# A change to a kernel

A Trainium2 kernel in raw Bass. Each change is traced through the code before it is run; then its result is given, and at the end why.

## The inputs

The reference program's inputs, by name, type and shape:

~~~text
x: float32 [128, 32, 256]
ctx_1024: float32 [128, 257, 256]
L0_xattn_Wq: float32 [256, 256]
L0_xattn_bq: float32 [256]
L0_xattn_Wk: float32 [256, 256]
L0_xattn_bk: float32 [256]
L0_xattn_Wv: float32 [256, 256]
L0_xattn_bv: float32 [256]
L0_xattn_Wo: float32 [256, 256]
L0_xattn_bo: float32 [256]
L0_attn_w_Q: float32 [256, 256]
L0_attn_w_K: float32 [256, 256]
L0_attn_w_V: float32 [256, 256]
L0_ffn_router_w: float32 [8, 256]
L0_ffn_w_gate: float32 [8, 512, 256]
L0_ffn_w_up: float32 [8, 512, 256]
L0_ffn_w_down: float32 [8, 256, 512]
L1_xattn_Wq: float32 [256, 256]
L1_xattn_Wo: float32 [256, 256]
L1_attn_W_qkv: float32 [256, 3072]
L1_attn_W_out: float32 [1024, 256]
L1_ffn_weight: float32 [256, 256]
~~~

## The kernel

This version passes the check below. Parts that the changes do not touch are left out, as marked.

~~~python
from contextlib import ExitStack
import numpy as np
import concourse.bass as bass
from concourse import mybir
F32 = mybir.dt.float32
F32R = mybir.dt.float32r
BF16 = mybir.dt.bfloat16
U32 = mybir.dt.uint32
I32 = mybir.dt.int32
ALU = mybir.AluOpType
ACT = mybir.ActivationFunctionType
AX_X = mybir.AxisListType.X
P = 128
B, T, D = 128, 32, 256
S = 257
S_EVEN = S + 1
KD = D // P
H = 16
BPG = P // T
# ... lines 20 to 22 left out
SP = SB * 32
# ... lines 24 to 27 left out
HG = 4
# ... lines 29 to 41 left out
BIT_UNITS = [range(g, g + GPS) for g in range(0, LAST, GPS)] + [range(g, g + 1) for g in range(LAST, G)]
LN_EPS = 1e-5
NEG_INF = -1e9
TABLES = {"ident": P, "pair_scale": 2, "causal": T, "cos": T, "sin": T, "ones": P, "below": P,
          "minus_half": GPS, "count": P, "from_end": 1}
# ... lines 47 to 52 left out
    def __init__(self, nc, stack, name, events, by=1):
        self.sem, self.name, self.by = stack.enter_context(nc.semaphore(name)), name, by
# ... lines 55 to 57 left out
    def at(self, *event):
        assert self.events[self.raised] == event, (self.name, self.events[self.raised], event)
        self.raised += 1
        return self.sem, self.by
class Engine:
    def __init__(self, do):
        self.do, self.seen = do, {}
    def wait_ge(self, count, *event):
        value = count.value[event]
        if self.seen.get(count.name, 0) < value:
            self.do.wait_ge(count.sem, value)
            self.seen[count.name] = value
# ... lines 70 to 75 left out
        before, self.emptied[slot] = self.emptied[slot], (count, *event)
# ... lines 77 to 91 left out
class Signals:
    def __init__(self, nc, stack):
        def count(name, events, by=1):
            return Count(nc, stack, name, events, by)
        def cross(*ranges, tags=CROSS):
            return grid(tags, *ranges)
# ... lines 98 to 104 stand in the diff
                           ("s1", ("qkv0", "qkv1", "qkv2", "out"))):
            for n in names:
                self.w_in[tag, n] = count(f"w_in_{tag}_{n}", [(i,) for i in range(pieces_of(tag, n))], 16)
        pieces = [(tag, n, i) for tag, n in self.w_in if n not in ("o", "router") and tag != "s0" for i in range(pieces_of(tag, n))]
        self.w_lo = count("w_lo", [piece for piece in pieces if piece[:2] not in POOL_SPLIT])
        self.gate_lo = count("gate_lo", grid(range(N_SPLIT)) + [piece for piece in pieces if piece[:2] in POOL_SPLIT])
        later = [n for n, piece in enumerate(pieces) if piece[0] != "x0"][0]
# ... lines 112 to 115 left out
        self.pad = count("pad", [("x0",), ("bq",), ("x1",)])
        self.ctx_in = [count(f"ctx_in{i}", cross(b[i::BPG]), 16) for i in range(BPG)]
        self.ctx_hi, self.ctx_lo = count("ctx_hi", cross(b)), count("ctx_lo", cross(b))
# ... lines 119 to 133 left out
        half = range(F1 // 512)
        self.s_v = count("s_v", grid(("s1",), g, half))
# ... lines 136 to 160 left out
        self.y_in, self.y_scaled, self.y_half, self.y_added, self.y_first = count("y_in", [(i, *piece) for i in s for piece in y_pieces(i)], 16), count("y_scaled", grid(s[1:], range(2))), count("y_half", grid(s[1:])), count("y_added", grid(s[1:])), count("y_first", grid(range(2)))
# ... lines 162 to 199 left out
class Weight(Split):
# ... lines 201 to 207 left out
    def load(self, sp):
        for i, stage in enumerate(self.stages):
            sp.do.dma_start(stage[:, 0:self.columns], self.dram[:, i * self.columns:(i + 1) * self.columns]).then_inc(
                *self.s.w_in[self.tag, self.name].at(i))
    def split_hi(self, act, *some):
        for i, stage in enumerate(self.stages):
            if some and i not in some:
                continue
            c = slice(i * self.columns, (i + 1) * self.columns)
            act.wait_ge(self.s.w_in[self.tag, self.name], len(self.stages) - 1)
            act.do.activation(self.hi[:, c], stage[:, 0:self.columns], ACT.Copy).then_inc(*self.s.w_hi.at(self.tag, self.name, i))
    def split_lo(self, engine, *some):
        for i, stage in enumerate(self.stages):
            if some and i not in some:
                continue
            c = slice(i * self.columns, (i + 1) * self.columns)
            engine.wait_ge(self.s.w_in[self.tag, self.name], len(self.stages) - 1)
            engine.wait_ge(self.s.w_hi, self.tag, self.name, i)
            engine.do.tensor_tensor(self.lo[:, c], stage[:, 0:self.columns], self.hi[:, c].bitcast(F32), ALU.subtract).then_inc(
                *self.lo_done.at(self.tag, self.name, i))
# ... lines 228 to 233 left out
class LayerNorm:
    def __init__(self, nc, stack, s, tag, X, consts, dest, buffers=1, on_act=False, tiles=None, held=1):
        self.s, self.tag, self.X, self.consts, self.dest, self.held = s, tag, X, consts, dest, held
# ... lines 237 to 249 left out
    def take_stats(self, dve, i, j):
# ... lines 251 to 254 left out
        if j == GPS - 1:
# ... lines 256 to 259 left out
            if self.on_act:
                dve.do.tensor_scalar(self.minus_mean[:, own], self.mv[:, own, 0], -1.0, None, ALU.mult).then_inc(*c.mean.at(tag, i))
    def root(self, pool, i):
        c, tag, own = self.c, self.tag, self.own(i)
        pool.wait_ge(c.var, tag, i)
        if self.on_act and i >= self.held:
            pool.wait_ge(c.xn, tag, i - self.held)
        pool.do.tensor_tensor(self.rstd[:, own], self.var[:, own], self.consts["minus_half"][:, :], ALU.pow).then_inc(*c.rstd.at(tag, i))
        if self.on_act:
            pool.wait_ge(c.rstd, tag, i)
            pool.wait_ge(c.mean, tag, i)
            pool.do.tensor_tensor(self.shift[:, own], self.minus_mean[:, own], self.rstd[:, own], ALU.mult).then_inc(*c.shift.at(tag, i))
    def scale(self, dve, i):
        c, tag, first = self.c, self.tag, self.own(i).start
# ... lines 274 to 281 left out
    def scale_on_act(self, act, i, some=range(GPS)):
        c, tag, first = self.c, self.tag, self.own(i).start
# ... lines 284 to 299 left out
    def turn(self, pe, i, k, ring):
        bank, emptied = ring.take(("xT", i, k), self.s.xT_lo, self.tag, i, k)
        self.turn_to(pe, i, k, bank, emptied)
    def at(self, t, i, k):
        return t[:, k, :] if t.shape[2] == GPS * P else t[:, k, i * GPS * P:(i + 1) * GPS * P]
# ... lines 305 to 308 left out
    def keep_lo(self, dve, i, k, ring, dest=None):
        dest = dest or self.dest
        dve.wait_ge(self.c.T, self.tag, i, k)
        dve.wait_ge(self.s.xT_hi, self.tag, i, k)
        dve.do.tensor_tensor(self.at(dest.lo, i, k), ring["xT", i, k][:, :], self.at(dest.hi, i, k).bitcast(F32),
                             ALU.subtract).then_inc(*self.s.xT_lo.at(self.tag, i, k))
# ... lines 315 to 317 left out
class Gates:
# ... lines 319 to 329 left out
    def load(self, sp, p):
        e, k = divmod(p, 2 * KD)
        if p:
            sp.wait_ge(self.s.gate_left, p - 1, "lo")
        sp.do.dma_start(self.whole[:, :], self.experts[e][:, k * HID:(k + 1) * HID]).then_inc(*self.s.gate_in.at(p))
    def split_hi(self, act, p):
        act.wait_ge(self.s.gate_in, p)
        if p:
            act.wait_ge(self.s.gate_left, p - 1, "lo")
        act.do.activation(self.hi[:, :], self.whole[:, :], ACT.Copy).then_inc(*self.s.w_hi.at("gate", p))
    def split_lo(self, pool, p):
        pool.wait_ge(self.s.w_hi, "gate", p)
        pool.do.tensor_tensor(self.whole[:, :].bitcast(F32R), self.whole[:, :], self.hi[:, :].bitcast(F32), ALU.subtract).then_inc(
            *self.s.gate_lo.at(p))
    def leave(self, sp, p):
        e, k = divmod(p, 2 * KD)
        at = (KD * e + k % KD) * HID
# ... lines 347 to 357 left out
class Ready:
# ... lines 359 to 364 left out
        tile = nc.alloc_sbuf_tensor_at("ready", [P, 2 * ctx], F32, offset=region)
# ... lines 366 to 372 left out
        self.ln = LayerNorm(nc, None, s, "s0", X, consts, None, 0, on_act=True, tiles=small, held=SG - 1)
# ... lines 374 to 376 left out
    def load(self, sp, names):
        for n in names:
            sp.do.dma_start(self.w[n], self.mats[n]).then_inc(*self.s.w_in["s0", n].at(0))
    def turn(self, pe, k, banks):
        bank, emptied = banks.take(("ready", k), self.s.t_xT, 0, k)
        self.ln.turn_to(pe, 0, k, bank, emptied)
    def keep_turned(self, act, k, banks):
        act.wait_ge(self.ln.c.T, "s0", 0, k)
        act.do.activation(self.xT[:, k, :], banks["ready", k][:, :], ACT.Copy).then_inc(*self.s.t_xT.at(0, k))
class Opening:
    EARLY = 3
# ... lines 388 to 403 left out
        stack.enter_context(nc.sbuf_tensor("opening", [P, self.size], F32))
# ... lines 405 to 407 left out
        self.ln = LayerNorm(nc, stack, s, "s1", X, consts, self.xT, on_act=True)
# ... lines 409 to 415 left out
    def load(self, sp, s, X, x_left, w, ctx, y_out):
        sp.wait_ge(s.up_ps, N_TILES - 1)
        sp.do.dma_start(X[:, 0:GPS, :], x_left[:, 0:GPS, :]).then_inc(*s.y_in.at(0, "x", 0, GPS))
        sp.do.dma_start(self.w_in[:, :], w.rearrange("p a b -> p (a b)")).then_inc(*s.w_in["x1", "q"].at(0))
        for b in range(self.EARLY):
            sp.do.dma_start(self.ctx_in[0][:, b, :, :], ctx[0][:, b, :, :]).then_inc(*s.ctx_in[b % BPG].at("x1", b))
        for n in range(3):
            sp.wait_ge(s.y_left[n], max(t for t in range(N_TILES) if t % 3 == n))
        for n in range(2):
            sp.do.dma_start(self.y_in[:, n, :, :], y_out.rearrange("(n i g p) d -> n i p g d", n=2, i=SG, p=P)[n, 0]).then_inc(
                *s.y_in.at(0, n, 0, GPS))
class CrossAttention:
    def __init__(self, nc, stack, s, tag, X, ctx, consts, mats, biases, first, share=None, y_out=None, x_left=None, gates=None, opening=None, ready=None):
        self.s, self.tag, self.X, self.ctx, self.consts, self.biases, self.first = s, tag, X, ctx, consts, biases, first
        self.share, self.y_out, self.x_left, self.gates = share, y_out, x_left, gates
# ... lines 431 to 436 left out
        self.opening, self.ready = opening, ready
        self.xT = opening.xT if opening else split("xT", [P, KD, GPS * P])
        self.ln = LayerNorm(nc, stack, s, tag, X, consts, self.xT, on_act=bool(opening))
# ... lines 440 to 451 left out
        self.v_is_k = "v" not in mats
        self.matrices = [n for n in "kvq" if n in mats]
        self.lag = 3 if self.v_is_k else 2
        self.of_ctx, self.of_x = (["q"], []) if self.v_is_k else (["k", "v"], ["q"])
        self.w = {n: Weight(nc, stack, s, tag, n, mats[n], [opening.w_in if opening else sb(f"w_in_{n}", [P, KD * D])])
                  for n in self.matrices}
        self.warm = sb("warm", [P, 1])
        self.w.setdefault("k", self.w["q"])
        self.w_out, self.w_out_dram = sb("w_o", [P, HG, D]), mats["o"]
        self.bq = sb("bq", [P, KD, 2]) if biases else None
        self.v_out = [nc.dram_tensor(f"v_out{i}_{tag}", (P, HG * SB * (XD + 1)), F32, kind="Internal").ap()
                      for i in range(4)] if self.v_is_k else None
        self.y_in = opening.y_in if opening else None
        self.ps = opening.ps if opening else stack.enter_context(nc.psum_tensor(f"ps_score_{tag}", [P, HG, 512], F32))
        self.banks = Ring([stack.enter_context(nc.psum_tensor(f"ps_{i}_{tag}", [P, 512], F32)) for i in range(3)])
        self.ps_v = stack.enter_context(nc.psum_tensor(f"ps_v_{tag}", [P, 2, HG, XD + 1], F32))
        assert not ready or nc.sbuf_base <= ready.limit
    def sync(self, sp):
        s, tag = self.s, self.tag
        def load_ctx(b):
            if b >= 2 * BPG:
                sp.wait_ge(s.ctx_hi, tag, b - 2 * BPG)
                sp.wait_ge(s.ctx_lo, tag, b - 2 * BPG)
            if b >= BPG:
                sp.wait_ge(s.ctx_in[b % BPG], tag, b - BPG)
            sp.do.dma_start(self.ctx_in[b // BPG % 2][:, b % BPG, :, :], self.ctx[b // BPG][:, b % BPG, :, :]).then_inc(
                *s.ctx_in[b % BPG].at(tag, b))
# ... lines 479 to 484 left out
        def place_v(b):
            if self.v_is_k:
# ... lines 487 to 493 left out
            for i in range(HG):
                rows = slice(i * T, (i + 1) * T)
                out = self.v_wide[b % 4][rows, i, :, :, :].rearrange("p r n d -> p r (n d)")
                if self.v_is_k:
# ... lines 498 to 501 left out
        def load_y(i, piece):
            n, begin, end = piece
# ... lines 504 to 511 left out
            for left in range(3):
                sp.wait_ge(s.y_left[left], max(t for t in range(N_TILES) if t % 3 == left))
            rows = self.y_out.rearrange("(n i g p) d -> n i p g d", n=2, i=SG, p=P)[n, i]
            sp.do.dma_start(self.y_in[:, n, begin:end, :], rows[:, begin:end, :]).then_inc(*s.y_in.at(i, n, begin, end))
# ... lines 516 to 527 stand in the diff
        if self.opening:
            for piece in y_pieces(1):
                load_y(1, piece)
        if self.first:
            for i in range(1, SG):
                load_x(sp, i)
        for i in range(B + 1):
            if self.v_is_k:
# ... lines 536 to 546 left out
            if i and i + 2 * BPG - 1 < B:
                load_ctx(i + 2 * BPG - 1)
            if self.opening and i == B - BPS:
                sp.wait_ge(s.y_added, SG - 1)
                self.opening.wq.load(sp)
            if self.gates:
                piece = self.gates.step(i, 0)
                if piece is not None:
                    self.gates.load(sp, piece)
                piece = self.gates.step(i, 2)
                if piece is not None:
                    self.gates.leave(sp, piece)
            if self.ready and i in (B - 6, B - 2):
                sp.wait_ge(s.ctx_hi, tag, i + 1)
                sp.wait_ge(s.ctx_lo, tag, i + 1)
                self.ready.load(sp, "qk" if i == B - 6 else "v")
        if self.opening:
            sp.wait_ge(s.ctx_hi, tag, B - 1)
            sp.wait_ge(s.ctx_lo, tag, B - 1)
            for w in self.opening.wkv:
                w.load(sp)
    def tensor(self, pe):
        s, tag, w, banks = self.s, self.tag, self.w, self.banks
        def project_q(n, m):
            bank, emptied = banks.take(("q", n, m), s.q, tag, n, m, 1)
            self.ln.await_turned(pe, n)
            if emptied:
                pe.wait_ge(*emptied)
            w["q"].await_split(pe)
            split_product(pe, bank[:, :], lambda k: w["q"].part(k, m * P, (m + 1) * P),
                          lambda k: self.xT.pair(lambda t: t[:, k, :]), KD).then_inc(*s.q_ps.at(tag, n, m))
        def project_k(b, m):
            bank, emptied = banks.take(("k", b, m), s.k, tag, b, m)
            pe.wait_ge(s.ctx_hi, tag, b)
            pe.wait_ge(s.ctx_lo, tag, b)
            pe.wait_ge(s.pad, tag)
            w["k"].await_split(pe)
            if emptied:
                pe.wait_ge(*emptied)
            split_product(pe, bank[:, 0:S_EVEN], lambda k: w["k"].part(k, m * P, (m + 1) * P),
                          lambda k: self.ctxT[b % 3].pair(lambda t: t[:, k, 0:S_EVEN]), KD).then_inc(*s.k_ps.at(tag, b, m))
        def project_v(b, j):
            bank, emptied = banks.take(("v", b, j), s.v, tag, b, j)
            pe.wait_ge(s.ctx_hi, tag, b)
            pe.wait_ge(s.ctx_lo, tag, b)
            pe.wait_ge(s.pad, tag)
            w["v"].await_split(pe)
            if emptied:
                pe.wait_ge(*emptied)
            split_product(pe, bank[:, 0:S_EVEN], lambda k: w["v"].part(k, j * P, (j + 1) * P),
                          lambda k: self.ctxT[b % 3].pair(lambda t: t[:, k, 0:S_EVEN]), KD).then_inc(*s.v_ps.at(b, j))
# ... lines 598 to 625 left out
        def project_out(a):
# ... lines 627 to 632 left out
            for r in range(HG):
                for c, (bank, _) in enumerate(out):
                    rows = slice(c * 2 * T, (c + 1) * 2 * T)
# ... lines 636 to 652 stand in the diff
                scores(i)
            if 0 <= i - self.lag < B:
                weigh_v(i - self.lag)
# ... lines 656 to 661 left out
            if i + 2 < B:
                if not self.v_is_k:
                    for half in range(2):
                        project_v(i + 2, half)
                for m in range(KD):
                    project_k(i + 2, m)
# ... lines 668 to 674 left out
            if n < SG and j in (8, 9):
                self.ln.turn(pe, n, j - 8, banks)
            if self.opening and n == SG and j in (8, 9):
                self.opening.ln.turn(pe, 0, j - 8, banks)
            if self.ready and 0 <= i - (B - 2) < KD:
                self.ready.turn(pe, i - (B - 2), banks)
            if n < SG and j in (12, 13):
                project_q(n, j - 12)
    def scalar(self, act):
        s, tag, banks = self.s, self.tag, self.banks
        def q(n, m):
# ... lines 686 to 688 left out
            if self.biases:
                act.wait_ge(s.pad, "bq")
            for x in range(2):
                act.do.activation(self.q[n % 2][:, m, :, x, :], banks["q", n, m][:, :].rearrange("p (s q) -> p s q", q=T),
                                  ACT.Identity, bias=self.bq[:, m, x:x + 1] if self.biases else 0.0,
                                  scale=self.consts["pair_scale"][:, x:x + 1]).then_inc(*s.q.at(tag, n, m, x))
        def ctx_hi(b):
            g, j = b // BPG, b % BPG
            act.wait_ge(s.ctx_in[b % BPG], tag, b)
            if b >= 3:
                act.wait_ge(s.k_ps, tag, b - 3, KD - 1)
            act.do.activation(self.ctxT[b % 3].hi[:, :, 0:S], self.ctx_in[g % 2][:, j, :, :], ACT.Copy).then_inc(
                *s.ctx_hi.at(tag, b))
        def k(b):
            if b >= 3:
                act.wait_ge(s.score, tag, b - 3)
                if self.v_is_k:
                    act.wait_ge(s.v, tag, b - 3, KD - 1)
            for m in range(KD):
                act.wait_ge(s.k_ps, tag, b, m)
                out, src = self.kT[b % 3][:, m, 0:S], banks["k", b, m][:, 0:S]
                if self.biases:
                    act.do.activation(out, src, ACT.Identity, bias=self.biases["k"][:, m:m + 1]).then_inc(*s.k.at(tag, b, m))
                else:
                    act.do.activation(out, src, ACT.Copy).then_inc(*s.k.at(tag, b, m))
        def exponentials(b):
            if b >= 3:
                act.wait_ge(s.prob_T, tag, b - 3)
            for r in range(HG):
                act.wait_ge(s.neg_max, tag, b, r // 2)
                act.do.activation(self.prob[b % 3][:, r, 0:S], self.ps[:, r, 0:S], ACT.Exp, bias=self.neg_max[b % 2][:, r:r + 1]).then_inc(
# ... lines 720 to 725 left out
            act.do.activation(self.attn[a % 2][:, :, k, :], banks["weighed", p][:, 0:P].rearrange("p (r q) -> p r q", q=T),
                              ACT.Copy).then_inc(*s.attn.at(tag, p))
        for n in self.of_ctx:
# ... lines 729 to 747 stand in the diff
                ctx_hi(i + 3)
            p, odd = divmod(i - self.lag - 3, 2)
            if self.opening and not odd and 0 <= p < B // 2:
# ... lines 751 to 753 left out
            if self.gates:
                piece = self.gates.step(i, 1)
                if piece is not None:
                    self.gates.split_hi(act, piece)
# ... lines 758 to 769 left out
            if self.opening and 0 <= i - (B - 2) < 2:
                act.wait_ge(s.k_ps, tag, B - 1, KD - 1)
                self.opening.wq.split_hi(act, i - (B - 2))
            if self.opening and i == B + 4:
                self.opening.ln.scale_on_act(act, 1)
            if self.ready and 0 <= i - (B - 2) < KD:
                act.wait_ge(s.ctx_lo, tag, B - 1)
                self.ready.keep_turned(act, i - (B - 2), banks)
            if n < SG and j in (12, 13):
                q(n, j - 12)
    def vector(self, dve):
        s, tag, banks = self.s, self.tag, self.banks
        def find_max(b, half):
# ... lines 783 to 785 left out
            r = slice(2 * half, 2 * half + 2)
            dve.do.tensor_reduce(self.neg_max[b % 2][:, r], self.ps[:, r, 0:S], AX_X, ALU.max, negate=True).then_inc(
                *s.neg_max.at(tag, b, half))
        def turn_v(b):
            if b >= 3:
                if self.v_is_k:
# ... lines 792 to 794 left out
            for m in range(KD):
                if self.v_is_k:
# ... lines 797 to 809 left out
        def keep_weighed(p):
# ... lines 811 to 816 left out
            dve.do.tensor_tensor(self.weighed[p % 2][:, :].rearrange("p (i d) -> p i d", d=XD), cells(self.ps_v[:, :, :, 0:XD]),
                                 self.inv[p % 2][:, :, :].rearrange("p c i -> p (c i)").unsqueeze(2).to_broadcast([P, 2 * HG, XD]),
                                 ALU.mult).then_inc(*s.weighed.at(tag, p))
        def keep_attn(p):
# ... lines 821 to 825 left out
            if self.biases:
                dve.do.tensor_tensor(out, src, self.biases["v"][:, :].unsqueeze(2).to_broadcast([P, HG, T]), ALU.add).then_inc(
# ... lines 828 to 838 left out
        if self.v_is_k:
# ... lines 840 to 842 left out
            for t in banks.tiles:
                dve.do.memset(t[:, S_EVEN:SP], 0.0)
        for t in self.prob:
            ins = dve.do.memset(t[:, :, S:SP], 0.0)
# ... lines 847 to 858 stand in the diff
            for n in range(2):
                for j in range(GPS):
                    ins = dve.do.scalar_tensor_tensor(out=self.X[:, j, :], in0=self.y_in[:, n, j, :], scalar=self.share[:, n, j:j + 1],
                                                      in1=self.X[:, j, :], op0=ALU.mult, op1=ALU.add)
                ins.then_inc(*s.y_first.at(n))
# ... lines 864 to 880 stand in the diff
            if not self.opening and not rest and a >= 0:
                add_out(2 * a)
                add_out(2 * a + 1)
            p, odd = divmod(i - self.lag - 3, 2)
# ... lines 885 to 890 left out
            if not odd and 0 <= p < B // 2 and not self.v_is_k:
# ... lines 892 to 894 left out
            if not odd and 0 <= p < B // 2 and self.v_is_k:
# ... lines 896 to 907 left out
            if n < SG and j in (8, 9):
                dve.wait_ge(s.q_ps, tag, n - 1, KD - 1)
                self.ln.keep_lo(dve, n, j - 8, banks)
            if self.opening and n == SG:
# ... lines 912 to 914 left out
                if j in (8, 9):
                    dve.wait_ge(s.q_ps, tag, SG - 1, KD - 1)
                    self.opening.ln.keep_lo(dve, 0, j - 8, banks)
# ... lines 918 to 920 left out
            if self.ready and i == B - 6:
                dve.wait_ge(s.ctx_hi, tag, B - BPG - 1)
                dve.wait_ge(s.ctx_lo, tag, B - BPG - 1)
                self.ready.ln.scale(dve, 0)
            if self.ready and 0 <= i - READY < (SG - 1) * GPS:
                group, of = divmod(i - READY, GPS)
                dve.wait_ge(s.x_bias, tag, i - READY)
                self.ready.ln.take_stats(dve, group, of)
            if not self.opening and n < SG and j in (4, 5):
                dve.wait_ge(s.x_in[1], SG - 1)
                for half in range(GPS // 2):
                    self.ln.take_stats(dve, n, (j - 4) * (GPS // 2) + half)
            if not self.opening and n < SG and j == 6:
                self.ln.scale(dve, n)
    def gpsimd(self, pool):
        s, tag = self.s, self.tag
        def ctx_lo(b):
            g, j = b // BPG, b % BPG
            pool.wait_ge(s.ctx_in[b % BPG], tag, b)
            if b >= 3:
                pool.wait_ge(s.k_ps, tag, b - 3, KD - 1)
            pool.wait_ge(s.ctx_hi, tag, b)
            pool.do.tensor_tensor(self.ctxT[b % 3].lo[:, :, 0:S], self.ctx_in[g % 2][:, j, :, :],
                                  self.ctxT[b % 3].hi[:, :, 0:S].bitcast(F32), ALU.subtract).then_inc(*s.ctx_lo.at(tag, b))
        def add_y(i, step):
            g, n = slice(i * GPS, (i + 1) * GPS), step % 2
            y = self.y_in[:, n, :, :]
            if step < 2:
                pool.wait_ge(s.y_in, i, *y_pieces(i)[-1])
                pool.do.tensor_tensor(y, y, self.share[:, n, g].unsqueeze(2).to_broadcast([P, GPS, D]), ALU.mult).then_inc(
# ... lines 951 to 954 left out
                    pool.wait_ge(s.y_half, i)
                pool.do.tensor_tensor(self.X[:, g, :], self.X[:, g, :], y, ALU.add).then_inc(*(s.y_added if n else s.y_half).at(i))
        def zero_v():
# ... lines 958 to 972 stand in the diff
                ctx_lo(i + 3)
            if self.gates:
                piece = self.gates.step(i, 1)
                if piece is not None:
                    self.gates.split_lo(pool, piece)
            if not self.opening and n < SG and j == 5:
                self.ln.root(pool, n)
            if self.opening and (i == 5 or j == 13 and n + 1 < SG):
                self.ln.root(pool, 1 if i == 5 else n + 1)
            if self.opening and n == SG and j == 5:
                self.opening.ln.root(pool, 0)
            if self.opening and 0 <= i - B < 2:
                pool.wait_ge(s.k_ps, tag, B - 1, KD - 1)
                self.opening.wq.split_lo(pool, i - B)
            if self.opening and i == B + 2:
                self.opening.ln.root(pool, 1)
            if self.ready and 0 <= i - READY < (SG - 1) * GPS and (i - READY) % GPS == GPS - 1:
                self.ready.ln.root(pool, (i - READY) // GPS)
# ... lines 991 to 995 left out
            if self.biases and not rest and a >= 0:
                for g in (2 * a, 2 * a + 1):
                    pool.wait_ge(s.x_out, tag, g)
                    pool.do.tensor_tensor(self.X[:, g, :], self.X[:, g, :], self.biases["o"][:, :], ALU.add).then_inc(
# ... lines 1000 to 1004 left out
class SelfSoftmax:
# ... lines 1006 to 1020 left out
    def mask(self, dve, g):
# ... lines 1022 to 1026 left out
        for r in range(self.order.R):
            ins = dve.do.scalar_tensor_tensor(out=self.cell(shifted)[:, r], in0=self.score[:, r], scalar=self.scale,
                                              in1=self.bound.unsqueeze(1).to_broadcast([P, self.order.NH, T]), op0=ALU.mult, op1=ALU.min)
# ... lines 1030 to 1045 left out
    def divide(self, dve, g):
# ... lines 1047 to 1051 left out
        dve.do.tensor_tensor(by_head(t["prob"][0][:, :]), by_head(t["prob"][0][:, :]),
                             t["inv"][e][:, :].unsqueeze(2).to_broadcast([P, H, T]), ALU.mult).then_inc(*s.s_even.at(g))
# ... lines 1054 to 1080 left out
        at, self.free = self.free, self.free + -(-int(np.prod(shape[1:])) * 4 // 32) * 32
        assert self.free <= self.end
        return self.nc.alloc_sbuf_tensor_at(name, shape, F32, offset=at)
class SelfAttention0:
    def __init__(self, nc, stack, s, X, consts, ready, w):
        self.s, self.X, self.consts = s, X, consts
        def sb(name, shape, dt=F32):
            return stack.enter_context(nc.sbuf_tensor(f"{name}_s0", shape, dt))
        self.ln, self.w = ready.ln, ready.w
# ... lines 1090 to 1114 left out
    def turn(self, pe, i, k, banks):
        bank, emptied = banks.take(("xT", i, k), self.s.t_xT, i, k)
        self.ln.turn_to(pe, i, k, bank, emptied)
# ... lines 1118 to 1178 left out
    def exponent(self, act, g):
# ... lines 1180 to 1183 left out
        act.do.activation(self.prob[e][:, :, :, :], self.shifted[e][:, :, :, :], ACT.Exp).then_inc(*s.s_exp.at("s0", g))
# ... lines 1185 to 1203 left out
    def normalise(self, dve, g):
# ... lines 1205 to 1210 left out
        dve.do.tensor_tensor(self.add[e][:, :].rearrange("p (h d) -> p h d", d=XD), src[:, :, 0:XD],
                             self.inv[e][:, :].unsqueeze(2).to_broadcast([P, H, XD]), ALU.mult).then_inc(*s.s_out.at("s0", g))
# ... lines 1213 to 1215 left out
class Router:
    def __init__(self, nc, stack, s, X, consts, mats, kept, xn_out, x_left):
        self.s, self.X, self.consts, self.mats, self.kept, self.xn_out, self.x_left = s, X, consts, mats, kept, xn_out, x_left
# ... lines 1219 to 1222 left out
        self.ln = LayerNorm(nc, stack, s, "moe", X, consts, None, 2, on_act=True)
# ... lines 1224 to 1226 left out
        self.top, self.which, self.which_f = sb("top", [P, GPS, 8]), sb("which", [P, GPS, 8], U32), sb("which_f", [P, GPS, 2])
    def load(self, sp):
        sp.wait_ge(self.s.v_zero, "s0")
        sp.do.dma_start(self.router[:, :, 0:E], self.mats["router"]).then_inc(*self.s.w_in["moe", "router"].at(0))
# ... lines 1231 to 1241 left out
    def turn(self, pe, i, k, banks):
        bank, emptied = banks.take(("rows", i, k), self.s.m_xT, i, k)
        self.ln.turn_to(pe, i, k, bank, emptied)
# ... lines 1245 to 1262 left out
    def exponent(self, act, i):
        act.wait_ge(self.s.route, i, 2)
        act.do.activation(self.prob[:, :, :], self.logit[:, :, :], ACT.Exp).then_inc(*self.s.route_exp.at(i))
# ... lines 1266 to 1275 left out
    def choose(self, dve, i):
# ... lines 1277 to 1284 left out
        dve.do.tensor_tensor(self.prob[:, :, :], self.prob[:, :, :], spread(self.stat[:, 1, :]), ALU.mult).then_inc(*s.route.at(i, 5))
# ... lines 1286 to 1314 left out
        self.s, self.consts, self.both = s, consts, both
# ... lines 1316 to 1322 left out
    def count(self, pe, i, banks):
        bank, emptied = banks.take(("count", i), self.s.plan, "placed", i)
        pe.wait_ge(self.s.route, i, ROUTE_STEPS - 1)
        if emptied:
            pe.wait_ge(*emptied)
        out = bank[:, 0:(GPS + 1) * E]
        for d in range(GPS + 1):
            ins = pe.do.matmul(out, (self.ones if d else self.below)[:, :],
                               self.both[:, i, GPS - d:2 * GPS + 1 - d, :].rearrange("p g e -> p (g e)"), start=d == 0, stop=d == GPS)
        ins.then_inc(*self.s.counted.at(i))
# ... lines 1333 to 1346 left out
        self.s, self.places, self.gates, self.w = s, places, gates, w
        self.self = SelfAttention0(nc, stack, s, X, consts, ready, w)
        self.router = Router(nc, stack, s, X, consts, mats, routed, xn_out, x_left)
        self.banks = Ring([stack.enter_context(nc.psum_tensor(f"ps_{i}_s0", [P, 512], F32)) for i in range(2)])
# ... lines 1351 to 1363 left out
        for g, now, j, after, rows, routed in self.steps():
# ... lines 1365 to 1381 left out
        a, router, banks = self.self, self.router, self.banks
# ... lines 1383 to 1385 left out
        for g, now, j, after, rows, routed in self.steps():
# ... lines 1387 to 1410 left out
        a, router, banks = self.self, self.router, self.banks
# ... lines 1412 to 1416 left out
        for g, now, j, after, rows, routed in self.steps():
# ... lines 1418 to 1437 left out
        a, router, banks = self.self, self.router, self.banks
# ... lines 1439 to 1445 left out
        for g, now, j, after, rows, routed in self.steps():
# ... lines 1447 to 1481 left out
        for g, now, j, after, rows, routed in self.steps():
# ... lines 1483 to 1488 left out
class Experts:
    def __init__(self, nc, stack, s, X, consts, gates, routed, places, w, w_down, xn_out, y_out, load_next):
        self.nc, self.s, self.consts, self.gates, self.hot, self.places, self.load_next = (
            nc, s, consts, gates, routed.hot, places, load_next)
# ... lines 1493 to 1525 left out
        self.banks = Ring([ps(str(i)) for i in range(4)])
# ... lines 1527 to 1541 left out
        s, banks = self.s, self.banks
# ... lines 1543 to 1617 left out
        s, banks = self.s, self.banks
# ... lines 1619 to 1647 left out
    def vector(self, dve):
        s, banks = self.s, self.banks
# ... lines 1650 to 1654 left out
        def plan():
            total = self.places.total[:, SG - 1, :]
            dve.wait_ge(s.plan, "placed", SG - 1)
            dve.do.tensor_scalar(self.ends[1][:, E:], total, 1.0 / P, (P / 2 - 0.5) / P, ALU.mult, ALU.add).then_inc(*s.plan.at("tiles"))
# ... lines 1659 to 1665 left out
            dve.do.scalar_tensor_tensor(out=self.place[:, :, :], in0=ends[:, E - 1:2 * E - 1].unsqueeze(1).to_broadcast([P, G, E]),
                                        scalar=float(P), in1=self.places.place[:, :, :], op0=ALU.mult, op1=ALU.add).then_inc(
# ... lines 1668 to 1676 left out
            dve.do.tensor_scalar(self.tile_f[:, :], self.slot[:, :], 1.0 / P, (P / 2 - 0.5) / P, ALU.mult, ALU.subtract).then_inc(
# ... lines 1678 to 1683 left out
        def plan_experts():
            ends = self.ends[1][0:1, E:].unsqueeze(1).to_broadcast([1, N_TILES, E])
            tiles = self.consts["count"][0:1, 0:N_TILES].unsqueeze(2).to_broadcast([1, N_TILES, E])
# ... lines 1687 to 1690 left out
            dve.do.tensor_scalar(self.w_at[:, :], self.owner[:, :], float(E - 1), float(W_EXPERT), ALU.min, ALU.mult).then_inc(
                *s.plan.at("w_at"))
            dve.do.tensor_scalar(self.hi_at[:, :], self.owner[:, :], float(E - 1), float(W_GATE), ALU.min, ALU.mult).then_inc(
                *s.plan.at("hi_at"))
            dve.do.tensor_scalar(self.w_row[:, :], self.owner[:, :], float(E - 1), float(P), ALU.min, ALU.mult).then_inc(
                *s.plan.at("w_row"))
        def code(c):
# ... lines 1698 to 1707 left out
            dve.do.tensor_scalar(self.coded[c % 2][:, :, 0, :], self.tile_hot[c % 2][:, :, :], self.consts["from_end"][:, 0:1], None,
                                 ALU.mult).then_inc(*s.coded_row.at(c))
        def decode():
# ... lines 1711 to 1717 left out
            dve.do.tensor_scalar(self.over[:, :], self.pair[:, :], float(B * T), -float(B * T), ALU.is_ge, ALU.mult).then_inc(
# ... lines 1719 to 1724 left out
        dve.do.tensor_copy(self.numbers[:, :], self.consts["count"][:, :]).then_inc(*s.plan.at("zero"))
# ... lines 1726 to 1748 left out
        for t in range(N_TILES + 1):
            if t:
                hidT_lo(t - 1)
            if t < N_TILES:
# ... lines 1753 to 1756 left out
                dve.do.tensor_tensor(self.hid[t % 2][:, :], self.up_ps[t % 2][:, :], self.silu[t % 2][:, :], ALU.mult).then_inc(*s.hid.at(t))
# ... lines 1758 to 1794 left out
class BitLinear:
    def __init__(self, nc, stack, s, X, consts, weight, banks, out):
        self.s, self.X, self.consts, self.weight, self.banks, self.out = s, X, consts, weight, banks, out
# ... lines 1798 to 1808 left out
    def load(self, sp):
        sp.do.dma_start(self.w32[:, :], self.weight.rearrange("p a b -> p (a b)")).then_inc(*self.s.bit_w_in.at())
# ... lines 1811 to 1817 left out
    def rows(self, u):
        first, last = BIT_UNITS[u][0], BIT_UNITS[u][-1]
# ... lines 1820 to 1829 left out
    def quantise_weight(self, dve):
        s, w32 = self.s, self.w32
        dve.wait_ge(s.bit_sum)
        dve.do.tensor_scalar(self.wscale[:, :], self.banks["bit_w"][:, 0:1], 1.0 / (D * D), 1e-8, ALU.mult, ALU.add).then_inc(
# ... lines 1834 to 1837 left out
        dve.do.tensor_scalar(w32[:, :], w32[:, :], self.inv_scale[:, 0:1], ROUND, ALU.mult, ALU.add).then_inc(*s.bit_w.at(3))
# ... lines 1839 to 1854 left out
    def root(self, pool, u):
        sg = self.columns(u)
        pool.wait_ge(self.s.bit_var, u)
        pool.do.tensor_tensor(self.rstd[:, sg], self.var[:, sg], self.consts["minus_half"][:, 0:len(BIT_UNITS[u])], ALU.pow).then_inc(
            *self.s.bit_rstd.at(u, "rstd"))
        pool.wait_ge(self.s.bit_rstd, u, "rstd")
        pool.do.tensor_tensor(self.shift[:, sg], self.minus_mean[:, sg], self.rstd[:, sg], ALU.mult).then_inc(
            *self.s.bit_rstd.at(u, "shift"))
# ... lines 1863 to 1871 left out
    def find_top(self, dve, u):
# ... lines 1873 to 1879 left out
        dve.do.tensor_scalar(self.back[:, sg], self.top[:, sg], self.wscale[:, 0:1], 1.0 / 127.0, ALU.mult, ALU.mult).then_inc(
# ... lines 1881 to 1893 left out
    def turn(self, pe, g):
        bank, emptied = self.banks.take(("z", g), self.s.bit_zT, g)
        pe.wait_ge(self.s.bit_row, self.unit(g), "z")
        if emptied:
            pe.wait_ge(*emptied)
        for k in range(KD):
            ins = pe.do.transpose(bank[:, k * P:(k + 1) * P], self.xn[g // GPS % 2][:, g % GPS, k * P:(k + 1) * P],
                                  self.consts["ident"][:, :])
        ins.then_inc(*self.s.bit_T.at(g))
# ... lines 1903 to 1917 left out
    def add(self, dve, g):
        dve.wait_ge(self.s.bit_y_ps, g)
        dve.wait_ge(self.s.bit_row, self.unit(g), "back")
        dve.do.scalar_tensor_tensor(out=self.X[:, g, :], in0=self.banks["bit_y", g][:, 0:D], scalar=self.back[:, g:g + 1],
                                    in1=self.X[:, g, :], op0=ALU.mult, op1=ALU.add).then_inc(*self.s.bit_x.at(g))
class SelfAttention1:
    def __init__(self, nc, stack, s, X, consts, mats, out, opening):
        self.s, self.X, self.consts = s, X, consts
# ... lines 1926 to 1929 left out
        self.ln = opening.ln
# ... lines 1931 to 1940 left out
        self.banks = Ring([opening.ps[:, i, :] for i in range(HG)])
# ... lines 1942 to 1973 left out
        for g, now, before, out, n, part, last in self.steps():
# ... lines 1975 to 1989 left out
    def tensor(self, pe):
        s, tag, banks = self.s, self.tag, self.banks
# ... lines 1992 to 2002 left out
        def project_v(g, c):
            n, j = g // GPS, g % GPS
            bank, emptied = banks.take(("v", g, c), s.s_v, tag, g, c)
            self.ln.await_turned(pe, n)
            if emptied:
                pe.wait_ge(*emptied)
            self.wqkv[2].await_split(pe)
            split_product(pe, bank[:, :], lambda k: self.xT[n % 2].pair(lambda a: a[:, k, j * P:(j + 1) * P]),
                          lambda k: self.wqkv[2].part(k, c * 512, (c + 1) * 512), KD).then_inc(*s.r_qkv_ps.at("v", g, c))
# ... lines 2012 to 2028 left out
        for g, now, before, out, n, part, last in self.steps():
# ... lines 2030 to 2092 left out
        s, tag, banks = self.s, self.tag, self.banks
# ... lines 2094 to 2111 left out
        for g, now, before, out, n, part, last in self.steps():
# ... lines 2113 to 2160 left out
    def vector(self, dve):
        s, tag, banks = self.s, self.tag, self.banks
# ... lines 2163 to 2167 left out
        def rotate(m):
# ... lines 2169 to 2179 left out
            dve.do.tensor_tensor(by_batch(self.w_tiles[m % W_TILES][:, :]), by_batch(bank[:, :]), sin, ALU.mult).then_inc(*s.r_w.at(m))
# ... lines 2181 to 2190 left out
        for g, now, before, out, n, part, last in self.steps():
# ... lines 2192 to 2266 left out
    def gpsimd(self, pool):
# ... lines 2268 to 2273 left out
        for g, now, before, out, n, part, last in self.steps():
            if g == 1:
                self.wqkv[2].split_lo(pool)
                self.wout.split_lo(pool)
            for m in self.blocks(g):
                rotate(m)
            if 1 < n < SG and part == 1:
                self.ln.root(pool, n)
            for u in self.ends_at(g - 3):
                self.bit.root(pool, u)
        for u in range(self.bit.unit(LAST - 1), len(BIT_UNITS)):
            self.bit.root(pool, u)
def build(nc, a, out):
    with ExitStack() as stack:
# ... lines 2288 to 2290 left out
        X = sb("X", [P, G, D])
        table = sb("constants", list(a["tables"].shape))
        starts = np.cumsum([0, *TABLES.values()])
        consts = {n: table[:, c:c + w] for (n, w), c in zip(TABLES.items(), starts.tolist())}
        biases = {n: sb("bias_" + n, [P, w]) for n, w in (("q", KD), ("k", KD), ("v", HG), ("o", D))}
        routed = Routed(nc, stack)
        xn_out, y_out = (nc.dram_tensor(n, (r, D), F32, kind="Internal").ap() for n, r in (("xn_out", B * T), ("y_out", 2 * B * T)))
# ... lines 2298 to 2306 stand in the diff
        def run(stage):
            with nc.Block() as block:
                @block.tensor
                def _(eng):
# ... lines 2311 to 2326 left out
                    dve.do = eng
                    stage.vector(dve)
        x_left = nc.dram_tensor("x_left", (P, G, D), F32, kind="Internal").ap()
        gates = Gates(nc, stack, s, a["moe_experts"])
# ... lines 2331 to 2337 stand in the diff
        with ExitStack() as both:
            w = ExpertWeights(nc, both)
            places = Places(nc, both, s, consts, routed.both)
            with ExitStack() as own:
                run(SelfAndRouter(nc, own, s, X, consts, {"router": a["moe_router"]}, ready, routed, places, w, xn_out, x_left, gates))
            with ExitStack() as own:
                run(Experts(nc, own, s, X, consts, gates, routed, places, w, a["moe_down"], xn_out, y_out, load_next))
# ... lines 2345 to 2351 left out
def tables():
# ... lines 2353 to 2359 left out
    out = {
        "ident": np.eye(P),
        "pair_scale": (rows[:, None] // XD % 2 == np.arange(2)[None, :]) * XD ** -0.5,
# ... lines 2363 to 2367 left out
        "count": np.tile(rows, (P, 1)),
        "from_end": P - 1 - rows[:, None],
        "minus_half": np.full((P, GPS), -0.5),
    }
    assert {n: t.shape[1] for n, t in out.items()} == TABLES
    return {"tables": np.concatenate([out[n] for n in TABLES], axis=1).astype(np.float32)}
BATCHES = np.arange(B).reshape(B // 8, 4, 2).transpose(0, 2, 1).reshape(-1)
def lay_out(i):
# ... lines 2376 to 2379 left out
    piece, row = np.arange(KD)[:, None], np.arange(P)[None, :]
    qk = columns(8 * piece + 2 * (row // T) + row // XD % 2, row % XD)
    self_qk = columns(4 * (row // T) + 2 * piece + row // XD % 2, row % XD)
    self_v = columns(4 * (2 * piece + row % T // XD) + row // T, row % XD)
    v = columns(8 * (row // 64) + 2 * (2 * piece + row % T // XD) + row // T % 2, row % XD)
# ... lines 2385 to 2417 left out
~~~

## The check

Each version is built for the chip and then run in the instruction-level simulator with its race detector on. The run must end, and the outputs must be finite and agree with the reference within bounds. A version can fail by a data race, a semaphore race, a deadlock, NaN or inf, wrong values, a read of memory that it has not written, or a refusal by the build. The simulator fills memory that was never written with NaN and refuses most reads of bytes that still belong to an earlier tile.

## Change 1, to the kernel above

~~~diff
--- before.py
+++ after.py
@@ -98,7 +98,8 @@
         def between(ranges, own):
             return cross(*ranges, tags=("x0",)) + grid(("s0",), *own) + cross(*ranges, tags=("x1",))
         b, g, s, k, h, p = range(B), range(G), range(SG), range(KD), range(HG), range(B // 2)
-        self.const_in = count("const_in", [("tables",), *[(n,) for n in "qkvo"]], 16)
+        self.table_in = count("table_in", [("tables",)], 16)
+        self.const_in = count("const_in", [(n,) for n in "qkvo"], 16)
         self.x_in = [count("x_in_first", [(0,)], 16), count("x_in_rest", [(i,) for i in s[1:]], 16)]
         self.w_in = {}
         for tag, names in (("x0", "kvqo"), ("s0", "qkv"), ("moe", ("router",)), ("x1", "qo"),
@@ -516,12 +517,16 @@
         if not self.opening:
             for n in self.of_ctx:
                 self.w[n].load(sp)
-        for b in range(self.opening.EARLY if self.opening else 0, BPG):
+        if self.first:
+            load_tables, load_biases, load_x = self.first
+            load_ctx(0)
+            load_x(sp, 0)
+            load_ctx(1)
+            load_tables(sp)
+            self.w["q"].load(sp)
+            load_biases(sp)
+        for b in range(self.opening.EARLY if self.opening else 2, BPG):
             load_ctx(b)
-        if self.first:
-            load_constants, load_x = self.first
-            load_constants(sp)
-            self.w["q"].load(sp)
         sp.do.dma_start(self.w_out[:, :, :], self.w_out_dram).then_inc(*s.w_in[tag, "o"].at(0))
         for b in range(BPG, 2 * BPG):
             load_ctx(b)
@@ -636,17 +641,28 @@
                     ins = pe.do.matmul(bank[:, 0:D], self.attn[a % 2][rows, r, :, :].rearrange("p k q -> p (k q)"),
                                        self.w_out[rows, r, :], start=r == 0, stop=r == HG - 1)
             ins.then_inc(*s.o_ps.at(tag, a))
-        for b in range(2):
-            if not self.v_is_k:
-                for half in range(2):
-                    project_v(b, half)
+        if self.opening:
+            for b in range(2):
+                for m in range(KD):
+                    project_k(b, m)
+            for k in range(KD):
+                self.ln.turn(pe, 0, k, banks)
             for m in range(KD):
-                project_k(b, m)
-        pe.wait_ge(s.const_in, "o")
-        for k in range(KD):
-            self.ln.turn(pe, 0, k, banks)
-        for m in range(KD):
-            project_q(0, m)
+                project_q(0, m)
+        else:
+            for half in range(2):
+                project_v(0, half)
+            for m in range(KD):
+                project_k(0, m)
+            pe.wait_ge(s.table_in, "tables")
+            for k in range(KD):
+                self.ln.turn(pe, 0, k, banks)
+            for half in range(2):
+                project_v(1, half)
+            for m in range(KD):
+                project_q(0, m)
+            for m in range(KD):
+                project_k(1, m)
         for i in range(B + self.lag + 4):
             n, j = i // BPS + 1, i % BPS
             if i < B:
@@ -729,19 +745,28 @@
             self.w[n].split_hi(act)
         for b in range(2):
             ctx_hi(b)
-        for n in self.of_x:
-            self.w[n].split_hi(act)
+        if self.opening:
+            for n in self.of_x:
+                self.w[n].split_hi(act)
+        act.wait_ge(s.table_in, "tables")
+        act.do.activation(self.warm[:, :], self.consts["minus_half"][:, 0:1], ACT.Exp)
         act.wait_ge(s.const_in, "o")
-        act.do.activation(self.warm[:, :], self.consts["minus_half"][:, 0:1], ACT.Exp)
         k(0)
         if self.opening:
             self.ln.scale_on_act(act, 0)
-        k(1)
+            k(1)
+        else:
+            for n in self.of_x:
+                self.w[n].split_hi(act)
         for piece in range(KD):
             self.ln.keep_hi(act, 0, piece, banks)
-        ctx_hi(2)
+        if self.opening:
+            ctx_hi(2)
         for m in range(KD):
             q(0, m)
+        if not self.opening:
+            k(1)
+            ctx_hi(2)
         for i in range(B + self.lag + 4):
             n, j = i // BPS + 1, i % BPS
             if i + 3 < B:
@@ -847,12 +872,6 @@
         ins.then_inc(*s.pad.at(tag))
         for n in self.of_ctx:
             self.w[n].split_lo(dve)
-        dve.wait_ge(s.const_in, "o")
-        if self.biases:
-            for m in range(KD):
-                ins = dve.do.tensor_scalar(self.bq[:, m, :], self.consts["pair_scale"][:, :], self.biases["q"][:, m:m + 1], None,
-                                           ALU.mult)
-            ins.then_inc(*s.pad.at("bq"))
         dve.wait_ge(s.x_in[0], 0)
         if self.opening:
             dve.wait_ge(s.y_in, 0, 1, 0, GPS)
@@ -864,17 +883,24 @@
                 dve.wait_ge(s.y_first, n)
         for j in range(GPS):
             self.ln.take_stats(dve, 0, j)
-        for n in self.of_x:
-            self.w[n].split_lo(dve)
         dve.wait_ge(s.pad, tag)
         turn_v(0)
         if not self.opening:
             self.ln.scale(dve, 0)
+        dve.wait_ge(s.const_in, "o")
+        dve.wait_ge(s.table_in, "tables")
+        if self.biases:
+            for m in range(KD):
+                ins = dve.do.tensor_scalar(self.bq[:, m, :], self.consts["pair_scale"][:, :], self.biases["q"][:, m:m + 1], None,
+                                           ALU.mult)
+            ins.then_inc(*s.pad.at("bq"))
+        for n in self.of_x:
+            self.w[n].split_lo(dve)
         lead = 1 if self.v_is_k else 2
+        for piece in range(KD):
+            self.ln.keep_lo(dve, 0, piece, banks)
         for b in range(1, lead):
             turn_v(b)
-        for piece in range(KD):
-            self.ln.keep_lo(dve, 0, piece, banks)
         for i in range(B + self.lag + 4):
             n, j = i // BPS + 1, i % BPS
             a, rest = divmod(i - self.lag - 10, BPS // 2)
@@ -958,15 +984,16 @@
             for t in self.v_wide:
                 ins = pool.do.memset(t[:, :, :, :, :], 0.0)
             ins.then_inc(*s.v_zero.at(tag))
-        if not self.opening:
-            zero_v()
         for b in range(2):
             ctx_lo(b)
+        pool.wait_ge(s.table_in, "tables")
+        self.ln.root(pool, 0)
+        if self.opening:
+            ctx_lo(2)
+        zero_v()
         pool.wait_ge(s.const_in, "o")
-        self.ln.root(pool, 0)
-        ctx_lo(2)
-        if self.opening:
-            zero_v()
+        if not self.opening:
+            ctx_lo(2)
         for i in range(B + self.lag + 4):
             n, j = i // BPS + 1, i % BPS
             if i + 3 < B:
@@ -2298,9 +2325,9 @@
         pe, dve, act, pool, sp = Engine(nc.tensor), Engine(nc.vector), Engine(nc.scalar), Engine(nc.gpsimd), Engine(nc.sync)
         def load_x(sp, i):
             sp.do.dma_start(X[:, i * GPS:(i + 1) * GPS, :], a["x"][:, i * GPS:(i + 1) * GPS, :]).then_inc(*s.x_in[i > 0].at(i))
-        def load_constants(sp):
-            load_x(sp, 0)
-            sp.do.dma_start(table[:, :], a["tables"]).then_inc(*s.const_in.at("tables"))
+        def load_tables(sp):
+            sp.do.dma_start(table[:, :], a["tables"]).then_inc(*s.table_in.at("tables"))
+        def load_biases(sp):
             for n, t in biases.items():
                 src = a["b_" + n]
                 sp.do.dma_start(t[:, :], src.partition_broadcast(P) if n == "o" else src).then_inc(*s.const_in.at(n))
@@ -2331,7 +2358,7 @@
         ready = Ready(nc, s, X, consts, {n: a["s0_" + n] for n in "qkv"})
         with ExitStack() as own:
             run(CrossAttention(nc, own, s, "x0", X, a["ctx"], consts, {n: a["x0_" + n] for n in "qkvo"}, biases,
-                               (load_constants, load_x), gates=gates, ready=ready))
+                               (load_tables, load_biases, load_x), gates=gates, ready=ready))
         opening = Opening(nc)
         def load_next(sp):
             opening.load(sp, s, X, x_left, a["x1_q"], a["ctx"], y_out)
~~~

### Trace

1. Hunks in order.
 - Signals: `const_in` loses its "tables" event and becomes q, k, v, o; a new count `table_in` holds one event, by 16.
 - `sync`: new order ctx 0, x group 0, ctx 1, tables, weight q, biases, then ctx from 2.
 - `tensor`: the opening (x1) and first (x0) prologues are separated; x0 interleaves v, k, xT, q in the three-bank ring.
 - `scalar`: `warm` waits for `table_in`; in x0 the q split moves after `k(0)`, and `k(1)` and `ctx_hi(2)` move to the end.
 - `vector`: bq and the const wait move after `scale`; the q split follows; `keep_lo` goes before `turn_v(1)`.
 - `gpsimd`: `zero_v` goes after `root`; in x0 `ctx_lo(2)` goes last.
 - `build`: `load_constants` becomes `load_tables` and `load_biases`, and the tuple gets three items.

2. Counts. `load_biases` iterates `biases`, built over q, k, v, o, which matches `[(n,) for n in "qkvo"]`, so the order assert in `at` holds. A wait on "o" is 64 = 4 x 16, the full total, so no subset of DMAs can meet it. The Trainium skill's DMA page warns that a value short of the total says nothing about which bytes landed; `table_in` is waited for at 16 of 16 with one DMA, so it is exact. Every printed wait on `const_in` names "o". Omitted lines that might name "tables" are not visible. One more semaphore is allocated; the total cannot be formed here.

3. SP. BPG = 128 // 32 = 4. x0 has `first` and no opening: ctx 0, 1, then `range(2, 4)`, so each of 0 to 3 is loaded once. `ctx_in[b % BPG]` is separate for each, and events 0, 4, ... keep their order. x1 uses `range(3, 4)` as before. `load_x` is unpacked before the later `if self.first` loop uses it. `load_ctx(4..7)` waits only for DMA completions. In x0 SP therefore issues every prologue load without needing an engine.

4. Is anything read before its constants land?
 - PE: `turn` uses the identity and follows `pe.wait_ge(s.table_in, "tables")`. PE's printed operands hold no bias.
 - ACT: `warm` and `q` read the table after `table_in`; `k(0)` reads bias k after the `const_in` wait.
 - Pool: `root` reads `minus_half` after `table_in`; bias o is read in the loop after the `const_in` wait.
 - DVE: `pair_scale` and bias q are read after both waits; `keep_attn` runs later still.
 - Moved ahead of the DVE waits are `take_stats`, `turn_v(0)` and `scale`. Their printed lines name mean, rstd and X; the rest of their bodies is left out. `rstd` is written by `root`, itself behind the table wait.

5. Ring slots in x0, PE order: v00→0, v01→1, k00→2, k01→0, xT0→1, xT1→2, v10→0, v11→1, q0→2, q1→0, k10→1, k11→2. Twelve takes, the same number as before, so the loop begins at slot 0 again. Each take waits for its predecessor's consumer: k01 for s.v(0,0); xT0 for s.v(0,1); xT1 for s.k(0,0); v10 for s.k(0,1); v11 for xT_lo(0); q0 for xT_lo(1); q1 for s.v(1,0); k10 for s.v(1,1); k11 for s.q(0,0,1).

6. Can that cycle with the other queues? Engines are walked in turn.
 - PE does v00, v01, k00 once the k and v splits, ctx_hi/lo(0) and pad exist; ACT, DVE and Pool produce these first.
 - DVE: stats, then `turn_v(0)`, which frees slots 0 and 1. PE does k01. DVE `scale` waits for rstd; Pool's `root` needs only var and the table. PE then does xT0.
 - ACT: `k(0)` has k00 and k01 and frees slots 2 and 0. PE does xT1 and v10. ACT then splits q hi, which lets DVE split q lo.
 - ACT `keep_hi` 0, 1; DVE `keep_lo` 0 frees slot 1 for v11, and `keep_lo` 1 frees slot 2 for q0.
 - DVE `turn_v(1)` needs v10 and v11, both issued without it; it frees slots 0 and 1 for q1 and k10.
 - ACT `q(0,0)` frees slot 2 for k11; `q(0,1)` follows q1, and `k(1)` follows k11. Then come `ctx_hi(2)` and Pool's `ctx_lo(2)`.
 The chain ends. Swapping `keep_lo` ahead of `turn_v(1)` on DVE is what v11 requires, and the diff does it.

7. First loop trip: `scores(0)` needs q and k of batch 0, present. `project_v(2, 0)` takes slot 0 behind s.q(0,1,1), then slot 1 behind s.k(1,0), and `project_k(2, 0)` slot 2 behind s.k(1,1); all come before ACT's loop. ctx_hi/lo(2) end the prologues. A middle trip and the last trip have unchanged lines and aligned slots.

8. Do the zero pads of the banks matter? `memset(t[:, S_EVEN:SP], 0.0)` clears columns from 258 up to SP. xT0 now fills slot 1 before v11, so those columns can hold transpose data when `turn_v(1)` reads, if its omitted lines read that far. They are written, finite values, and v_ps follows the transpose on PE. `prob[:, :, S:SP]` is zero, so stray rows weigh nothing. Later batches shared slots with xT already, in either order. No NaN arises.

9. Event order asserts. `w_hi` and `w_lo`: k, v, q on ACT and DVE, still that order. `pad`: x0 by the memsets, then bq, both on DVE; `q` waits for "bq" before reading. v_ps, k_ps, s.v and s.k keep ascending b. `seen` in Engine only drops waits already met.

10. `zero_v` later on Pool in x0: its memset raises `v_zero`. The lines of `place_v` that would wait for it are left out. x1 already ran `zero_v` after `ctx_lo(2)` through the same methods, so that code could not rely on it being first; this suggests, without proving, a wait. No loop arises: Pool reaches `zero_v` after `root(0)`, whose var is made before `turn_v(0)`.

11. x1 path: PE's two `project_k`, turn, q keep their order; ACT's k0, scale, k1, keep_hi, ctx_hi(2), q likewise; `lead` is 1, so DVE's swap is empty; Pool has root, ctx_lo(2), zero_v. The bias block is skipped. The removed PE wait on "o" concerned data landed long before, and PE saw `table_in` in x0.

12. Operands: none is new in engine or memory; the bq instruction is moved verbatim. PSUM: each slot is handed over by a completion count from its reader, so PE does not write a bank while ACT or DVE reads it.

13. Weighing: no printed fault stands. The riskiest new access is PE writing v11 over xT0 in slot 1, closed by its wait on xT_lo(0), raised by the `keep_lo` that now precedes `turn_v(1)`. Residual risk lies in the omitted bodies of `place_v`, `take_stats` and `turn_v`. The forecast is a pass.

Verdict before the run: it passes the check (chance of passing: 86 in 100).

### Result

The version passed the check.

## Why change 1 passed

A near version failed with a semaphore race:

~~~text
SemaphoreRace: Pool (I-11970) waits for semaphore $100 const_in >= 16, which can be met by SP (I-10494) (incremented it to 16) and also by SP (I-10499) (incremented it to 80): on hardware the wait may pass after either.
~~~

From that version to this one:

~~~diff
--- before.py
+++ after.py
@@ -99,5 +99,6 @@
             return cross(*ranges, tags=("x0",)) + grid(("s0",), *own) + cross(*ranges, tags=("x1",))
         b, g, s, k, h, p = range(B), range(G), range(SG), range(KD), range(HG), range(B // 2)
-        self.const_in = count("const_in", [("tables",), *[(n,) for n in "qkvo"]], 16)
+        self.table_in = count("table_in", [("tables",)], 16)
+        self.const_in = count("const_in", [(n,) for n in "qkvo"], 16)
         self.x_in = [count("x_in_first", [(0,)], 16), count("x_in_rest", [(i,) for i in s[1:]], 16)]
         self.w_in = {}
@@ -654,5 +655,5 @@
             for m in range(KD):
                 project_k(0, m)
-            pe.wait_ge(s.const_in, "o")
+            pe.wait_ge(s.table_in, "tables")
             for k in range(KD):
                 self.ln.turn(pe, 0, k, banks)
@@ -748,6 +749,7 @@
             for n in self.of_x:
                 self.w[n].split_hi(act)
+        act.wait_ge(s.table_in, "tables")
+        act.do.activation(self.warm[:, :], self.consts["minus_half"][:, 0:1], ACT.Exp)
         act.wait_ge(s.const_in, "o")
-        act.do.activation(self.warm[:, :], self.consts["minus_half"][:, 0:1], ACT.Exp)
         k(0)
         if self.opening:
@@ -887,4 +889,5 @@
             self.ln.scale(dve, 0)
         dve.wait_ge(s.const_in, "o")
+        dve.wait_ge(s.table_in, "tables")
         if self.biases:
             for m in range(KD):
@@ -984,9 +987,10 @@
         for b in range(2):
             ctx_lo(b)
-        pool.wait_ge(s.const_in, "tables")
+        pool.wait_ge(s.table_in, "tables")
         self.ln.root(pool, 0)
         if self.opening:
             ctx_lo(2)
         zero_v()
+        pool.wait_ge(s.const_in, "o")
         if not self.opening:
             ctx_lo(2)
@@ -2323,5 +2327,5 @@
             sp.do.dma_start(X[:, i * GPS:(i + 1) * GPS, :], a["x"][:, i * GPS:(i + 1) * GPS, :]).then_inc(*s.x_in[i > 0].at(i))
         def load_tables(sp):
-            sp.do.dma_start(table[:, :], a["tables"]).then_inc(*s.const_in.at("tables"))
+            sp.do.dma_start(table[:, :], a["tables"]).then_inc(*s.table_in.at("tables"))
         def load_biases(sp):
             for n, t in biases.items():
~~~

The change could most easily break at Pool's early `root(0)`, which reads `minus_half` from the table while the bias loads may still be in flight. It holds because the table has its own count, `self.table_in`, with one event: `pool.wait_ge(s.table_in, "tables")` waits for 16, and only the table DMA adds to that semaphore.

In the near version the table was the first of five events on `const_in`, and Pool waited with `pool.wait_ge(s.const_in, "tables")`, a value of 16 out of 5 x 16 = 80. The message shows that this wait can be met by SP's I-10494, which brought the count to 16, and also by I-10499, which brought it to 80. These are likely the table load and the last bias load.

The Trainium skill's DMA page gives the reason. Engines' increments from a later DMA can fill the count before an earlier DMA has landed, so DMAs in flight together need separate semaphores unless the wait is for their full total, or each increment it does not count is ordered after the wait or after the increments it counts.

The remaining printed waits on `const_in` name "o", now 4 x 16 = 64, the full total. Pool's added `pool.wait_ge(s.const_in, "o")` also stands before its loop reads `self.biases["o"]`. In the kernel before the change, Pool waited for "o" at the full 80 before `root`, so no partial count was awaited there.

On a chip. No chip run of this version is shown, and a pass in the simulator leaves that open.

The trace in hindsight. The forecast was right. Step 2 decided it: `table_in` is awaited at 16 of 16 with one DMA, and "o" at 64 = 4 x 16, the full total. It closes exactly the fault of the near version, although step 13 ranks the reuse of slot 1 as riskier. One sentence of step 4 is false: the printed lines of `take_stats` name the mean, but no printed line of `take_stats`, `turn_v` or `scale` names `rstd` or `X`; the forecast did not hang on it. The twelve takes and their slots recount correctly, and the q, v and k chain ends. Steps 4, 8 and 10 rested partly on left-out bodies, step 10 by inference. The pass settles, for the simulator, the doubts over `place_v`, `take_stats`, `turn_v` and unseen waits on "tables".

To carry over. When a wait for several DMAs on one semaphore is moved earlier to wait for only the first, check that its value is the full total of what may be in flight on that semaphore; otherwise the first load needs its own, unless each increment that the wait does not count is ordered after the wait or after the increments it counts.
